# A change to a kernel

A Trainium2 kernel in raw Bass. Each change is traced through the code before it is run; then its result is given, and at the end why.

## The inputs

From the reference program:

~~~python
kernel_name = 'mk_xattn_ffn_d4_seqx_r8_8037a9'
~~~

The reference program's inputs, by name, type and shape:

~~~text
x: float32 [32, 56, 128]
ctx_768: float32 [32, 1500, 96]
mask_BxS2_bf1: bool [32, 1500]
L0_xattn_Wq: float32 [128, 128]
L0_xattn_bq: float32 [128]
L0_xattn_Wkv: float32 [256, 96]
L0_xattn_bkv: float32 [256]
L0_xattn_Wo: float32 [128, 128]
L0_xattn_bo: float32 [128]
L0_ffn_gate_w: float32 [9, 128]
L0_ffn_dyn_gate_w: float32 [8, 64, 128]
L0_ffn_dyn_up_w: float32 [8, 64, 128]
L0_ffn_dyn_down_w: float32 [8, 128, 64]
L0_ffn_sh_gate_w: float32 [1, 256, 128]
L0_ffn_sh_up_w: float32 [1, 256, 128]
L0_ffn_sh_down_w: float32 [1, 128, 256]
L1_xattn_Wq: float32 [128, 1024]
L1_xattn_Wk: float32 [96, 1024]
L1_xattn_Wv: float32 [96, 1024]
L1_xattn_Wo: float32 [1024, 128]
L1_xattn_bo: float32 [128]
L1_ffn_router_w: float32 [4, 128, 4]
L1_ffn_router_b: float32 [4, 4]
L1_ffn_ln_g: float32 [4, 4, 128]
L1_ffn_ln_b: float32 [4, 4, 128]
L1_ffn_w1: float32 [4, 4, 128, 512]
L1_ffn_b1: float32 [4, 4, 512]
L1_ffn_w2: float32 [4, 4, 512, 128]
L1_ffn_b2: float32 [4, 4, 128]
L2_xattn_Wq: float32 [128, 128]
L2_xattn_Wk: float32 [96, 128]
L2_xattn_Wv: float32 [96, 128]
L2_xattn_Wo: float32 [128, 128]
L2_ffn_Wg: float32 [8, 128]
L2_ffn_W1: float32 [8, 256, 128]
L2_ffn_W2: float32 [8, 256, 128]
L2_ffn_W3: float32 [8, 128, 256]
L3_xattn_Wq: float32 [128, 128]
L3_xattn_bq: float32 [128]
L3_xattn_Wk: float32 [96, 128]
L3_xattn_bk: float32 [128]
L3_xattn_Wv: float32 [96, 128]
L3_xattn_bv: float32 [128]
L3_ffn_weight: float32 [128, 128]
L3_ffn_bias: float32 [128]
~~~

## The kernel

This version passes the check below. Parts that the changes do not touch are left out, as marked.

~~~python
from contextlib import ExitStack
import concourse.bass as bass
from concourse import mybir
F32 = mybir.dt.float32
F32R = mybir.dt.float32r
U8 = mybir.dt.uint8
U32 = mybir.dt.uint32
ALU = mybir.AluOpType
ACT = mybir.ActivationFunctionType
AX = mybir.AxisListType
P = 128
D = 128
B, L = 32, 56
S, C = 1500, 96
T = B * L
NT = T // P
KT, NK = 12, 125
BANKS, BK = 3, 500
GT = KT // BANKS
CR = C + 2
# ... lines 21 to 32 left out
class Stage:
# ... lines 34 to 44 left out
    def sem(self, name):
        self.sems.append(self.nc.alloc_semaphore(f"{self.name}_{name}"))
        return self.sems[-1]
def chain(eng, sem):
    count = [0]
    def link(ins):
        count[0] += 1
        ins.then_inc(sem, 1)
        eng.wait_ge(sem, count[0])
    return link
def constants(nc, g):
    with ExitStack() as ctx:
        st = Stage(nc, ctx, "const")
        cleared, dved = st.sem("cleared"), st.sem("dve")
        block = ctx.enter_context(nc.Block())
        @block.vector
        def _(dve):
# ... lines 62 to 64 left out
            link(dve.memset(g.xnt[:, T:T + 2 * PAIR], 0.0))
            link(dve.memset(g.half[:], -0.5))
        @block.gpsimd
        def _(pool):
# ... lines 69 to 72 left out
            pool.iota(g.iota8[:], [[1, 8]], base=0, channel_multiplier=0,
                      allow_small_or_imprecise_dtypes=True).then_inc(cleared, 1)
            pool.wait_ge(cleared, 5)
            pool.affine_select(out=g.ident[:], in_=g.ident[:], compare_op=ALU.not_equal, fill=1.0, base=0,
                               pattern=[[-1, P]], channel_multiplier=1).then_inc(cleared, 1)
            pool.affine_select(out=g.tri[:], in_=g.tri[:], compare_op=ALU.is_ge, fill=0.0, base=0,
                               pattern=[[1, P]], channel_multiplier=-1).then_inc(cleared, 1)
            def band(tile, cols, width, n):
                pool.affine_select(out=tile, in_=tile, compare_op=ALU.is_ge, fill=0.0, base=0,
                                   pattern=[[-width, cols]], channel_multiplier=1).then_inc(cleared, 1)
                pool.wait_ge(cleared, n + 1)
                pool.affine_select(out=tile, in_=tile, compare_op=ALU.is_ge, fill=0.0, base=width - 1,
# ... lines 85 to 87 left out
def context_prep(nc, g, ctx_d, mask_d, ctx_t):
    with ExitStack() as ctx:
# ... lines 90 to 94 left out
        loaded = [st.sem(f"loaded{n}") for n in range(2)]
        stored = [st.sem(f"stored{n}") for n in range(2)]
        mask_in, mask_done, mask_out = st.sem("mask_in"), st.sem("mask_done"), st.sem("mask_out")
        turned, kept = st.sem("turned"), st.sem("kept")
# ... lines 99 to 117 left out
        @block.tensor
        def _(pe):
            def pair(i, first):
                for h in range(2):
                    pe.wait_ge(loaded[h], 32 * (i + 1))
                    for k in range(BANKS):
                        if not first:
                            pe.wait_ge(kept, 6 * i + 3 * h + k - 5)
                        for q in range(GT):
                            m = pe.transpose(ps[3 * h + k][0:C, q * NK:(q + 1) * NK], nat[:, h, k * GT + q, :],
                                             g.ident[0:NK, 0:NK])
                        m.then_inc(turned, 1)
            pair(0, True)
            for i in range(1, NP):
                pair(i, False)
        @block.vector
        def _(dve):
            dve.wait_ge(mask_in, 16)
            dve.tensor_scalar(maskf[:].rearrange("b (t p) -> b t p", t=KT),
                              mask8[:].rearrange("b (p t) -> b t p", t=KT), -1.0, None, ALU.add
                              ).then_inc(mask_done, 1)
            dve.wait_ge(mask_done, 1)
            dve.tensor_scalar(maskf[:], maskf[:], BIG, None, ALU.mult).then_inc(mask_done, 1)
            def pair(i, first):
                for h in range(2):
                    for k in range(BANKS):
                        dve.wait_ge(turned, 6 * i + 3 * h + k + 1)
                        if not first and k == 0:
                            dve.wait_ge(stored[h], 16 * i)
                        dve.tensor_copy(tr[0:C, h, k * BK:(k + 1) * BK], ps[3 * h + k][0:C, 0:BK]).then_inc(kept, 1)
            pair(0, True)
            for i in range(1, NP):
                pair(i, False)
        @block.scalar
        def _(act):
            for i in range(0, NP):
                for h in range(2):
                    act.wait_ge(kept, 6 * i + 3 * h + 3)
                    act.dma_start(ctx_t[bass.ds(2 * i + h, 1), 0:C, :].rearrange("o r s -> (o r) s"), tr[:, h, :]
# ... lines 157 to 163 stand in the diff
        xc, sq = xn, st.sb("sq", [P, NT, D])
        mu, var, rstd = st.sb("mu", [P, NT]), st.sb("var", [P, NT]), st.sb("rstd", [P, NT])
        psa = [st.ps(f"psa{n}", [P, 4, P]) for n in range(4)]
        psb = [st.ps(f"psb{n}", [P, 4, P]) for n in range(4)]
        turned, mixed, dved, powed, back, varred, normed, kept, centred, squared = (st.sem(x) for x in (
            "turned", "mixed", "dved", "powed", "back", "varred", "normed", "kept", "centred", "squared"))
        groups = [(n, 4 * n, min(4 * n + 4, NT)) for n in range(4)]
        block = ctx.enter_context(nc.Block())
        def bc(x, a, b):
            return x[:, a:b].rearrange("p (t o) -> p t o", o=1).broadcast_to([P, b - a, D])
        if prefetch is not None:
            @block.sync
            def _(sp):
                prefetch(sp)
        @block.tensor
        def _(pe):
            for n, a, b in groups if addt is not None else ():
                for t in range(a, b):
                    m = pe.transpose(psa[n][:, t - a, :], addt[:, t * P:(t + 1) * P], g.ident[:])
                m.then_inc(turned, 1)
            for n, a, b in groups if norm else ():
                pe.wait_ge(normed, n + 1)
                for t in range(a, b):
                    m = pe.transpose(psb[n][:, t - a, :], xn[:, t, :], g.ident[:])
                m.then_inc(back, 1)
        @block.vector
        def _(dve):
            link = chain(dve, dved)
            def variance(link, n, a, b):
                dve.wait_ge(squared, n + 1)
                link(dve.tensor_reduce(var[:, a:b], sq[:, a:b, :], AX.X, ALU.add))
                dve.tensor_scalar(var[:, a:b], var[:, a:b], 1.0 / D, EPS, ALU.mult, ALU.add).then_inc(varred, 1)
            for n, a, b in groups:
                v = base[:, a:b, :]
                if plus is not None:
                    hid, gs = plus
                    dve.wait_ge(turned, n + 1)
                    for t in range(a, b):
                        dve.scalar_tensor_tensor(hid[:, t, :], hid[:, t, :], gs[:, t:t + 1], psa[n][:, t - a, :],
                                                 ALU.mult, ALU.add).then_inc(mixed, 1)
                    dve.wait_ge(mixed, b)
                    link(dve.tensor_tensor(v, v, hid[:, a:b, :], ALU.add))
                elif addt is not None:
                    dve.wait_ge(turned, n + 1)
                    link(dve.tensor_tensor(v, v, psa[n][:, 0:b - a, :], ALU.add))
                if norm:
                    link(dve.tensor_reduce(mu[:, a:b], v, AX.X, ALU.add))
                    link(dve.tensor_scalar(mu[:, a:b], mu[:, a:b], 1.0 / D, None, ALU.mult))
                    dve.tensor_tensor(xc[:, a:b, :], v, bc(mu, a, b), ALU.subtract).then_inc(centred, 1)
                    if n > 0:
                        variance(link, *groups[n - 1])
            if norm:
                variance(link, *groups[-1])
            for n, a, b in groups if norm else ():
                dve.wait_ge(powed, n + 1)
# ... lines 219 to 227 stand in the diff
                act.wait_ge(centred, n + 1)
                act.activation(sq[:, a:b, :], xc[:, a:b, :], ACT.Square).then_inc(squared, 1)
            for n, a, b in groups if norm else ():
                act.wait_ge(back, n + 1)
                act.activation(xnt[:, a * P:b * P].rearrange("p (t c) -> p t c", c=P), psb[n][:, 0:b - a, :],
                               ACT.Copy).then_inc(kept, 1)
def attend_turned(nc, g, name, ctx_t, masked, ob, wk, wq3, bq3, wv, wo6):
    quads, qd = 4, P // 4
    ur, hr = 2 * L, HEADS // 2 * L
    units, groups = hr // ur, 3
    gw = 3 * L
    kr = 3 * qd + (1 if masked else 0)
    kt = 4 * qd
    parts = 4 if masked else 3
    halves, total = 4 * NP, 2 * NP
    dve_sets, pool_sets = 15 if masked else 13, 4
    turns = ("T0 T1 T2 X0 T3 T4 X1 T5 T6 X2 T7 T8 T9 T10 T11", "T0 X0 T1 T2 X1 T3 T4 X2 T5 T6 T7 T8 T9 T10 T11")
    where = {(hf, x[0], int(x[1:])): p for hf in range(2) for p, x in enumerate(turns[hf].split())}
    with ExitStack() as ctx:
        st = Stage(nc, ctx, name + "m")
        raw = st.sb("raw", [CO, 2, S])
        k_hi, k_lo = st.sb("k_hi", [P, S], F32R), st.sb("k_lo", [P, S], F32R)
        ks = st.sb("ks", [kt, 2, quads, S], F32R)
        qf, qp = st.sb("qf", [3 * qd, TC]), st.sb("qp", [3 * qd, TC], F32R)
        qs = st.sb("qs", [P, 2, HEADS * L], F32R)
        vals = st.sb("vals", [NK, 2, KT, 2 * groups, qd])
        prob_t = st.sb("prob_t", [NK, 3, 4, hr])
        bank_max, neg_max = st.sb("bank_max", [ur, 2, units, BANKS]), st.sb("neg_max", [ur, 2, units])
        shift, at_unit = st.sb("shift", [ur, 2, units, 8], F32R), st.sb("at_unit", [qd, units])
        own, ones_at, mine3 = st.sb("own", [P, quads]), st.sb("ones_at", [P, 3]), st.sb("mine3", [P, 3])
        sel = st.sb("sel", [P, P])
        o_sb, own_o = st.sb("o_sb", [P, 2, 3 * gw]), st.sb("own_o", [P, 3 * gw])
        av_sum, rec = st.sb("av_sum", [P, gw]), st.sb("rec", [P, gw])
        av = st.sb("av", [P, 2 * groups, 2, L])
        ps_s = st.ps("ps_s", [P, BANKS, 512])
        ring = [st.ps(f"ring{n}", [P, 512]) for n in range(3)]
        ps_o, ps_m = st.ps("ps_o", [P, 512]), st.ps("ps_m", [P, 512])
        raw_in = [st.sem(f"raw_in{h}") for h in range(2)]
        keys_in = [st.sem(f"keys_in{n}") for n in range(quads)]
        (prepared, filled, k_made, high_made, k_kept, v_made, v_kept, q_made, q_biased, q_rounded, q_split,
         picked, scored, maxed, combined, max_high, max_split, shift_made, shifted, turned, exped, summed, o_kept,
         den_made, inverted, own_made, paired, reduced, av_made, projected, out_kept) = (st.sem(x) for x in (
# ... lines 270 to 280 left out
        def pairs(eng, half):
            for h in range(1, 4):
                half(-1, h)
            for h in range(4):
                half(0, h)
            for i in range(1, NP - 2):
                for h in range(4):
                    half(i, h)
            for i in (NP - 2, NP - 1):
                for h in range(4):
                    half(i, h)
            half(NP, 0)
            half(NP, 1)
        @block.sync
        def _(sp):
# ... lines 296 to 315 left out
            def half(i, h):
# ... lines 317 to 329 left out
            pairs(sp, half)
# ... lines 331 to 335 left out
        def _(pool):
# ... lines 337 to 381 left out
            def half(i, h):
# ... lines 383 to 401 left out
            pairs(pool, half)
        @block.tensor
        def _(pe):
# ... lines 405 to 509 left out
            def queries(i):
# ... lines 511 to 513 left out
                for x in range(quads):
                    r = pe.matmul(ps_m[0:3 * qd, x * PAIR:(x + 1) * PAIR], wq3[:, x, :],
                                  g.xnt[:, bass.ds(j * PAIR, PAIR)], start=True, stop=True)
# ... lines 517 to 525 left out
            def half(i, h):
# ... lines 527 to 552 left out
            pairs(pe, half)
        @block.vector
        def _(dve):
# ... lines 556 to 607 left out
            def half(i, h):
# ... lines 609 to 656 left out
            pairs(dve, half)
        @block.scalar
        def _(act):
# ... lines 660 to 693 left out
            def out(i):
                act.wait_ge(projected, i)
                act.activation(g.addt[:, bass.ds((i - 1) * PAIR, PAIR)], ps_m[:, 0:PAIR], ACT.Identity,
                               bias=ob[:, 0:1]).then_inc(out_kept, 1)
            def half(i, h):
# ... lines 699 to 716 left out
            pairs(act, half)
def attend_heads(nc, g, name, ctx_d, ctx_t, ob, a_w, vo):
# ... lines 719 to 727 left out
    with ExitStack() as ctx:
        st = Stage(nc, ctx, name + "m")
        cxt = st.sb("cxt", [C, 2, 2, S], F32R)
# ... lines 731 to 736 left out
        on_t = [st.sb("on_t", [C, 2, width]), g.xn[0:C, :, :].rearrange("p t d -> p (t d)").rearrange(
# ... lines 738 to 741 left out
        keys_in = [st.sem(f"keys_in{h}") for h in range(2)]
        (vals_in, keys_high, keys_low, vals_high, vals_low, scored, bank_maxed, maxed, exped, added, denned, divided, turned,
         high, low, summed, o_kept, q_made, q_high, q_kept, projected, out_kept) = (st.sem(x) for x in (
# ... lines 745 to 766 left out
        def _(sp):
            def load_keys(n, b):
                sp.dma_start(cxt[:, b, 1, :].bitcast(F32), ctx_t[bass.ds(n, 1), 0:C, :].rearrange("o r s -> (o r) s")
# ... lines 770 to 790 left out
        def _(pool):
# ... lines 792 to 797 left out
            def split_keys(n, i, b, c):
                at = slice(c * BK, (c + 1) * BK)
                pool.wait_ge(keys_in[b], 16 * (i + 1))
                split(cxt[:, b, 1, at].bitcast(F32), cxt[:, b, 0, at], cxt[:, b, 1, at], keys_high, keys_low, 3 * n + c + 1)
# ... lines 802 to 831 left out
        def _(pe):
            def queries(i, q):
# ... lines 834 to 838 left out
                for h in range(hq):
                    m = pe.matmul(ps_q[0:C, h * PAIR:(h + 1) * PAIR], a_w[:, q * hq + h, 0:C],
                                  g.xnt[:, bass.ds(i * PAIR, PAIR)], start=True, stop=True)
                m.then_inc(q_made, 1)
            def scores(i, u, b):
# ... lines 844 to 849 left out
                for k in range(BANKS):
# ... lines 851 to 853 left out
                    for n, (part, w) in enumerate(((qhi, 0), (qhi, 1), (qlo, 0))):
                        m = pe.matmul(ps_s[:, k, 0:BK], part[:, b, h, rows], cxt[:, h, w, keys], start=(n == 0),
# ... lines 856 to 959 left out
        def _(act):
# ... lines 961 to 967 left out
                    act.activation(prob[:, s, k * BK:(k + 1) * BK], ps_s[:, k, 0:BK], ACT.Exp,
                                   bias=neg_max[:, s:s + 1], accum_out=bank_den[:, s, k:k + 1]).then_inc(exped, 1)
            def high_part(i, u):
                v = nu * i + u
                done = 6 * i + free_at[u]
                if up(done):
                    act.wait_ge(summed, done)
                for k in range(BANKS):
                    act.wait_ge(turned, BANKS * v + k + 1)
                    act.activation(prob_t[:, 0, k * GT:(k + 1) * GT, place[u], :],
                                   ps_t[k][0:NK, :].rearrange("p (t r) -> p t r", t=GT), ACT.Copy).then_inc(high, 1)
            def keep_sums(i, h, x, b):
                n = 2 * i + h
                act.wait_ge(summed, 3 * n + x + 1)
                if h == 0 and x == 0 and up(i - 1):
                    act.wait_ge(projected, i - 1)
                m, k = members[x][0], len(members[x])
                act.activation(on_t[b][:, h, m * P:(m + k) * P], ps_o[0:C, 0:k * P], ACT.Copy).then_inc(o_kept, 1)
            def out(i):
                act.wait_ge(projected, i + 1)
                act.activation(g.addt[:, bass.ds(i * PAIR, PAIR)], ps_q[:, 0:PAIR], ACT.Identity,
                               bias=ob[:, 0:1]).then_inc(out_kept, 1)
            def step(i, u, b):
                if live(i, u, 0):
                    exps(i, u)
                if u in pieces:
                    d, h, x, _, last = pieces[u]
                    if last == KT and among(i + d, NP):
                        keep_sums(i + d, h, x, b if d == 0 else 1 - b)
                if projects(i, u):
                    out(i - 1)
                if live(i, u, 1):
                    high_part(*((i, u - 1) if u > 0 else (i - 1, nu - 1)))
            rounds(act, step)
RING = 4
class HeldContext:
    def __init__(self, stage, ctx_d, ctx_t):
        self.cxt = stage.sb("cxt", [CR, RING, 2, S])
# ... lines 1006 to 1012 stand in the diff
    def load_natural(self, sp, v):
        for rows in SPLIT:
            sp.dma_start(self.cn[rows, v % RING, :, :], self.ctx_v[rows, 2 * v:2 * v + 2, :]
                         ).then_inc(self.natural_in[v % RING], 16)
    def load_first(self, sp):
        for v in range(RING):
            self.load_turned(sp, v)
            self.load_natural(sp, v)
def attention(nc, g, name, ctx_d, ctx_t, heads, kc, scale, loads, turns, masked, q_bias, mask_row, vo_direct, held=None):
    hc = heads // kc
    by_values = heads == HEADS and kc == 1
    with ExitStack() as outer:
        so = Stage(nc, outer, name)
        if by_values:
            wk, wv = so.sb("wk", [CO, P]), so.sb("wv", [CO, P])
            wq3, cb = so.sb("wq3", [P, 4, 96]), so.sb("bq3", [96, 4])
            wo6 = so.sb("wo6", [P, 6, D])
        else:
            a_w = so.sb("a", [P, heads, CR])
            vo = so.sb("vo", [CO, heads, D])
            cb = so.sb("cb", [CR, heads])
        ob = so.sb("ob", [P, 1])
        with ExitStack() as ctx:
            st = Stage(nc, ctx, name + "w")
            buf = {n: st.sb(n, shape) for n, shape, _ in loads}
            if not by_values:
                wkm, wvm = st.sb("wkm", [P, heads, CR]), st.sb("wvm", [P, heads, CO])
            ps = [st.ps(f"ps{n}", [P, 512]) for n in range(8)]
            cleared, loaded, made, kept, mixed = (st.sem(x) for x in ("cleared", "loaded", "made", "kept", "masked"))
            if by_values:
                rep = st.sb("rep", [P, 4, 4, P // 4])
                rep6 = st.sb("rep6", [P, 6, 4, P // 4])
                tile = dict(buf, cb=cb, ob=ob)
            else:
                tile = dict(buf, wkm=wkm, wvm=wvm, a=a_w, vo=vo, cb=cb, ob=ob)
            clears = [(tile[n][:], v) for n, v in masked["clear"]]
            if mask_row and not by_values:
                clears += [(cb[C:CR, :], 1.0), (cb[C:CO, :], 0.0)]
# ... lines 1051 to 1055 left out
            for k in range(0 if by_values else kc):
                for h0 in range(0, hc, hg):
                    a, b = k * hc + h0, k * hc + h0 + hg
                    jobs.append((lambda k=k: tile["wq"][:, k, :], lambda a=a, b=b: wkm[:, a:b, :], D, hg * CR,
                                 lambda a=a, b=b: a_w[:, a:b, :], scale))
            if q_bias and not by_values:
                for h in range(heads):
                    jobs.append((lambda h=h: wkm[:, h, :], lambda: tile["bq"][:, 0:1], CR, 1,
# ... lines 1064 to 1089 left out
            def _(pe):
                pe.wait_ge(loaded, 16 * len(moves))
                for n, (lhs, rhs, rows, cols, _, _) in enumerate(jobs):
# ... lines 1093 to 1096 left out
                    if rhs is None:
# ... lines 1098 to 1104 left out
            def _(dve):
# ... lines 1106 to 1110 left out
                for n, (_, _, rows, cols, dst, sc) in enumerate(jobs):
                    if n == nturn:
# ... lines 1113 to 1126 left out
                        for q, (dst_w, src_w, w) in enumerate(() if by_values else ((wkm, "wkT", CR), (wvm, "wvT", CO))):
# ... lines 1128 to 1156 left out
        with ExitStack() as ctx:
            st = Stage(nc, ctx, name + "m")
            cxt, cn = held.cxt, held.cn.rearrange("p v n (t c) -> p v n t c", t=KT)
            qs = st.sb("qs", [CR, 2, slots, width])
# ... lines 1161 to 1164 left out
            on = st.sb("on", [P, 2, CO])
# ... lines 1166 to 1169 left out
            (ones_set, scored, bank_maxed, maxed, exped, turned, kept_dve, kept_act, summed, added, denned, normed,
             o_turned, o_kept, q_made, q_kept, projected, out_kept) = (st.sem(x) for x in (
                 "ones_set", "scored", "bank_maxed", "maxed", "exped", "turned", "kept_dve", "kept_act", "summed",
                 "added", "denned", "normed", "o_turned", "o_kept", "q_made", "q_kept", "projected", "out_kept"))
            block = ctx.enter_context(nc.Block())
            def sequences(u):
                u %= nu
                return [2 * u, 2 * u + 1]
            peel = -(-4 // nu)
            behind = 1 + 3 // nu
            def steps(eng, step):
                for i in range(peel):
                    for u in range(nu):
                        step(i, u)
                for i in range(peel, ng - 1):
                    for u in range(nu):
                        step(i, u)
                for u in range(nu):
                    step(ng - 1, u)
                for u in range(4):
                    step(ng, u)
            def live(i, u, lag):
                return not isinstance(i, int) or 0 <= nu * i + u - lag < total
            def later(i, u, lag):
                return not isinstance(i, int) or nu * i + u - lag > 0
            @block.sync
            def _(sp):
                for v in range(RING, total):
                    sp.wait_ge(scored, BANKS * (v - RING + 1))
                    held.load_turned(sp, v)
                    sp.wait_ge(summed, v - RING + 1)
                    held.load_natural(sp, v)
                for r in range(RING):
                    sp.wait_ge(held.turned_in[r], 16 * (total // RING))
                    sp.wait_ge(held.natural_in[r], 32 * (total // RING))
            @block.tensor
            def _(pe):
                def queries(i):
                    if i > 0:
                        pe.wait_ge(q_kept, i)
                    if i > 3:
                        pe.wait_ge(out_kept, i - 3)
                    pe.matmul(ps_q[0:CR, 0:tg], a_w[:, 0, :], g.xnt[:, bass.ds(i * tg, tg)], start=True, stop=True
# ... lines 1213 to 1218 stand in the diff
                    for k in range(BANKS):
                        if later(i, u, 0):
                            pe.wait_ge(exped, BANKS * (v - 1) + k + 1)
                        keys = slice(k * BK, (k + 1) * BK)
                        for x, h in enumerate(sequences(u)):
                            m = pe.matmul(ps_s[x * width:(x + 1) * width, k, 0:BK], qs[:, i % 2, h, :],
                                          cxt[:, v % RING, x, keys], start=True, stop=True)
                        m.then_inc(scored, 1)
                def turn(i, u, k):
                    v = nu * i + u
                    pe.wait_ge(exped, BANKS * v + k + 1)
                    if k < 2:
                        if later(i, u, 0):
                            pe.wait_ge(*((kept_dve, 2 * v) if k == 0 else (kept_act, v)))
                    else:
                        pe.wait_ge(kept_dve, 2 * v + 1)
                    for q in range(GT):
                        t = k * GT + q
                        m = pe.transpose(ps_t[(BANKS * u + k) % 2][0:NK, q * P:(q + 1) * P],
                                         prob[:, u % 2, t * NK:(t + 1) * NK], g.ident[:])
                    m.then_inc(turned, 1)
                def sums(i, u):
                    v = nu * i + u
                    pe.wait_ge(kept_dve, 2 * v + 2)
                    pe.wait_ge(kept_act, v + 1)
                    pe.wait_ge(held.natural_in[v % RING], 32 * (v // RING + 1))
                    if later(i, u, 0):
                        pe.wait_ge(normed, v)
                    for t in range(KT):
                        for n, h in enumerate(sequences(u)):
                            at = slice(n * width, (n + 1) * width)
                            m = pe.matmul(ps_o[at, 0:C], prob_t[:, u % 2, t, at], cn[:, v % RING, n, t, :],
                                          start=(t == 0), stop=(t == KT - 1))
                    m.then_inc(summed, 1)
                def o_turn(i, u):
                    v = nu * i + u
                    pe.wait_ge(normed, v + 1)
                    if later(i, u, 0):
                        pe.wait_ge(o_kept, v)
# ... lines 1258 to 1284 left out
            def _(dve):
                def queries(i):
                    dve.wait_ge(q_made, i + 1)
                    dve.tensor_tensor(qs[:, i % 2, :, 0:L], ps_q[0:CR, 0:tg].rearrange("p (b c) -> p b c", b=slots),
                                      cb[:, 0:1].rearrange("p (b c) -> p b c", b=1).broadcast_to([CR, slots, L]), ALU.add
# ... lines 1290 to 1298 left out
                    dve.tensor_reduce(neg_max[:, s:s + 1], bank_max[:, s, :], AX.X, ALU.max, negate=True
                                      ).then_inc(maxed, 1)
                def keep(i, u, k):
                    v = nu * i + u
                    dve.wait_ge(turned, BANKS * v + k + 1)
                    if later(i, u, 1):
                        dve.wait_ge(summed, v - 1)
                    dve.tensor_copy(prob_t[:, u % 2, k * GT:(k + 1) * GT, :],
                                    ps_t[(BANKS * u + k) % 2][0:NK, :].rearrange("p (t r) -> p t r", t=GT)
                                    ).then_inc(kept_dve, 1)
                def denominator(i, u):
                    s = u % 2
                    v = nu * i + u
                    dve.wait_ge(exped, BANKS * (v + 1))
                    if later(i, u, 1):
                        dve.wait_ge(normed, v - 1)
                    dve.tensor_reduce(den[:, s:s + 1], bank_den[:, s, :], AX.X, ALU.add).then_inc(added, 1)
                    dve.wait_ge(added, v + 1)
                    dve.reciprocal(den[:, s:s + 1], den[:, s:s + 1]).then_inc(denned, 1)
                def normalise(i, u):
                    s = u % 2
                    v = nu * i + u
                    dve.wait_ge(summed, v + 1)
                    dve.wait_ge(denned, v + 1)
                    if later(i, u, 1):
                        dve.wait_ge(o_turned, v - 1)
                    dve.tensor_scalar(on[:, s, 0:C], ps_o[:, 0:C], den[:, s:s + 1], None, ALU.mult
                                      ).then_inc(normed, 1)
                def step(i, u):
                    if live(i, u, 0):
                        maxima(i, u)
                    if live(i, u, 1):
                        keep(i, u - 1, 0)
                        keep(i, u - 1, 1)
                    if live(i, u, 1):
                        denominator(i, u - 1)
                    if live(i, u, 2):
                        normalise(i, u - 2)
                    if u == 0 and i + 1 < ng:
# ... lines 1338 to 1345 stand in the diff
            def _(act):
                def exps(i, u):
                    s = u % 2
                    v = nu * i + u
                    act.wait_ge(maxed, v + 1)
                    if later(i, u, 1):
                        act.wait_ge(turned, BANKS * (v - 1))
                        act.wait_ge(added, v - 1)
                    for k in range(BANKS):
                        act.activation(prob[:, s, k * BK:(k + 1) * BK], ps_s[:, k, 0:BK], ACT.Exp,
                                       bias=neg_max[:, s:s + 1], accum_out=bank_den[:, s, k:k + 1]).then_inc(exped, 1)
                def keep(i, u):
                    v = nu * i + u
                    act.wait_ge(turned, BANKS * (v + 1))
                    if later(i, u, 1):
                        act.wait_ge(summed, v - 1)
                    act.activation(prob_t[:, u % 2, 2 * GT:KT, :],
                                   ps_t[(BANKS * u + 2) % 2][0:NK, :].rearrange("p (t r) -> p t r", t=GT),
                                   ACT.Copy).then_inc(kept_act, 1)
                def o_keep(i, u):
                    v = nu * i + u
                    act.wait_ge(o_turned, v + 1)
                    if u % nu == 0 and (not isinstance(i, int) or v > 0):
                        act.wait_ge(projected, i + u // nu)
                    flat = on_t[:].rearrange("p b c -> p (b c)")
                    act.activation(flat[:, u % nu * P:(u % nu + 1) * P], ps_r[0:CO, 0:P], ACT.Copy
                                   ).then_inc(o_kept, 1)
                def out(i):
                    act.wait_ge(projected, i + 1)
                    act.activation(g.addt[:, bass.ds(i * tg, tg)], ps_q[:, 0:tg], ACT.Identity,
                                   bias=ob[:, 0:1]).then_inc(out_kept, 1)
                def step(i, u):
                    if live(i, u, 0):
                        exps(i, u)
                    if (u - 4) % nu == nu - 1 and live(i, u, 4):
                        out(i + (u - 4) // nu)
                    if live(i, u, 3):
                        o_keep(i, u - 3)
# ... lines 1384 to 1394 left out
def logits(nc, g, name, xt, experts, w_dram, b_dram, w_turned, out):
    with ExitStack() as ctx:
# ... lines 1397 to 1399 left out
        loaded, turned, kept, made, done = (st.sem(x) for x in ("loaded", "turned", "kept", "made", "done"))
        n_in = 1 + (b_dram is not None)
        block = ctx.enter_context(nc.Block())
        @block.sync
        def _(sp):
            if b_dram is not None:
# ... lines 1406 to 1409 left out
        def _(pe):
# ... lines 1411 to 1414 left out
            for t in range(NT):
                if b_dram is not None:
                    pe.matmul(psl[:, t, :], g.ones[0:1, :], bias[:], start=True, stop=False)
                m = pe.matmul(psl[:, t, :], xt[:, t * P:(t + 1) * P], w[:], start=b_dram is None, stop=True)
# ... lines 1419 to 1429 left out
        one = g.ident[0:experts, e:e + copies].rearrange("e (c o) -> e c o", o=1).broadcast_to([experts, copies, width])
        ins = act.activation(cols, one, ACT.Copy)
    return ins
def turn_weights(nc, g, name, experts, src, dst, runs, pick_r):
    with ExitStack() as ctx:
        st = Stage(nc, ctx, name)
        ps = [st.ps(f"ps{n}", [P, 512]) for n in range(4)]
        cleared, made, high, kept, picked = (st.sem(x) for x in ("cleared", "made", "high", "kept", "picked"))
# ... lines 1438 to 1463 left out
def route_mixer(nc, g, full, gw):
    with ExitStack() as ctx:
# ... lines 1466 to 1475 left out
        dved, asked, exped, masked, counted = (st.sem(x) for x in ("dved", "asked", "exped", "masked", "counted"))
# ... lines 1477 to 1571 left out
def route_top2(nc, g, name, lg, experts, of_probs, w, wsum):
    with ExitStack() as ctx:
# ... lines 1574 to 1578 left out
        dved, asked, exped = st.sem("dved"), st.sem("asked"), st.sem("exped")
        block = ctx.enter_context(nc.Block())
        @block.vector
        def _(dve):
# ... lines 1583 to 1613 left out
            if wsum is not None:
# ... lines 1615 to 1620 left out
def raw_weights(stage, packs, up_srcs, down_srcs):
    raw = [stage.sb(f"raw{n}", [P, packs, D]) for n in range(2)] + [stage.sb("raw2", [P, packs * P])]
    loaded = stage.sem("raw_in")
# ... lines 1624 to 1630 left out
def gated_mlp(nc, g, name, packs, raw, loaded, n_in, pick, experts, gwt):
    with ExitStack() as outer:
        so = Stage(nc, outer, name)
        wg, wu, wd = ([so.sb(f"{n}{part}", [P, packs, D], F32R) for part in ("hi", "lo")] for n in ("wg", "wu", "wd"))
        with ExitStack() as ctx:
            st = Stage(nc, ctx, name + "w")
            ps = [st.ps(f"ps{n}", [P, 512]) for n in range(8)]
            made, high, kept = st.sem("made"), st.sem("high"), st.sem("kept")
# ... lines 1639 to 1658 left out
        with ExitStack() as ctx:
# ... lines 1660 to 1667 left out
            (x_high, x_low, gated, made, silued, upped, weighted, h_high, h_low, added, kept) = (st.sem(x) for x in (
# ... lines 1669 to 1704 left out
            def _(act):
                for c in range(NC):
                    at = slice(c * TC, (c + 1) * TC)
                    act.activation(xh[:, at], g.xnt[:, at], ACT.Copy).then_inc(x_high, 1)
# ... lines 1709 to 1711 left out
                def out(c):
                    act.wait_ge(added, packs * (c + 1))
                    act.activation(g.addt[:, bass.ds(c * TC, TC)], ps_y[:, 0:TC], ACT.Copy).then_inc(kept, 1)
# ... lines 1715 to 1738 left out
            def _(dve):
                for c in range(NC):
                    at = slice(c * TC, (c + 1) * TC)
                    dve.wait_ge(x_high, c + 1)
                    dve.tensor_tensor(xl[:, at], g.xnt[:, at], xh[:, at].bitcast(F32), ALU.subtract).then_inc(x_low, 1)
# ... lines 1744 to 1759 left out
def moe_front(nc, g, m, hid, hid_t, gs, rw, rb, router_in, gw, gwt, pick_r, w1, w2, w1s, w2s, loaded):
    first = m == 0
    with ExitStack() as ctx:
        st = Stage(nc, ctx, f"m{m}n")
        xc, sq = g.xn, st.sb("sq", [P, NT, D])
# ... lines 1765 to 1771 left out
        (turned, mixed, raw_turned, raw_kept, scored, biased, rows_made, dved, centred, squared, varred, powed, normed,
         back, kept, asked, exped, ranked, gated, gate_turned, gate_high, gate_low, cleared, picked, w_high,
         w_low) = (st.sem(x) for x in (
             "turned", "mixed", "raw_turned", "raw_kept", "scored", "biased", "rows_made", "dved", "centred",
             "squared", "varred", "powed", "normed", "back", "kept", "asked", "exped", "ranked", "gated",
             "gate_turned", "gate_high", "gate_low", "cleared", "picked", "w_high", "w_low"))
        groups = [(n, 4 * n, min(4 * n + 4, NT)) for n in range(4)]
# ... lines 1779 to 1784 left out
        def _(pe):
# ... lines 1786 to 1790 left out
            for n, a, b in groups if not first else ():
                for t in range(a, b):
                    r = pe.transpose(psa[n][:, (t - a) * P:(t - a + 1) * P], g.addt[:, t * P:(t + 1) * P], g.ident[:])
# ... lines 1794 to 1809 left out
            for n, a, b in groups:
                pe.wait_ge(normed, n + 1)
                for t in range(a, b):
                    r = pe.transpose(psb[n][:, t - a, :], g.xn[:, t, :], g.ident[:])
# ... lines 1814 to 1820 left out
        def _(dve):
# ... lines 1822 to 1845 left out
            for n, a, b in groups:
                dve.wait_ge(powed, n + 1)
                dve.tensor_tensor(g.xn[:, a:b, :], xc[:, a:b, :], bc(rstd, a, b), ALU.mult).then_inc(normed, 1)
# ... lines 1849 to 1879 left out
        def _(pool):
            for n, a, b in groups:
                pool.wait_ge(varred, n + 1)
                pool.tensor_tensor(rstd[:, a:b], var[:, a:b], g.half[:, a:b], ALU.pow).then_inc(powed, 1)
# ... lines 1884 to 1887 left out
        def _(act):
# ... lines 1889 to 1918 left out
            for n, a, b in groups:
                act.wait_ge(back, n + 1)
                act.activation(g.xnt[:, a * P:b * P].rearrange("p (t c) -> p t c", c=P), psb[n][:, 0:b - a, :],
# ... lines 1922 to 1928 left out
def moe_layer(nc, g, name, w1s, w2s, b1, b2, lng, lnb, gwt, pick_r, prefetch):
    with ExitStack() as ctx:
# ... lines 1931 to 1937 left out
        scaled, x_high, x_low, upped, gelued, h_high, h_low, summed, spread_, wkept, yed, added = (
            st.sem(x) for x in ("scaled", "x_high", "x_low", "upped", "gelued", "h_high", "h_low", "summed", "spread",
                                "wkept", "yed", "added"))
        block = ctx.enter_context(nc.Block())
        if prefetch is not None:
            @block.sync
            def _(sp):
                prefetch(sp)
# ... lines 1946 to 2010 left out
        def _(dve):
            def scale(c, e, first):
# ... lines 2013 to 2015 left out
                dve.tensor_scalar(xe[:, e % 2, :], g.xnt[:, bass.ds(c * TC, TC)], lng[:, e:e + 1], lnb[:, e:e + 1],
# ... lines 2017 to 2022 left out
            def add(c, e):
                m = 4 * c + e
                dve.wait_ge(summed, 4 * (m + 1))
                out = g.addt[:, bass.ds(c * TC if e >= 0 else c * TC - TC, TC)]
# ... lines 2027 to 2056 left out
def mx_linear(nc, g, w_d, b_d):
    with ExitStack() as ctx:
# ... lines 2059 to 2061 left out
        loaded, dved, quantised = st.sem("loaded"), st.sem("dved"), st.sem("quantised")
        turned, kept, made, done = st.sem("turned"), st.sem("kept"), st.sem("made"), st.sem("done")
# ... lines 2064 to 2074 left out
        def _(dve):
# ... lines 2076 to 2098 left out
            s, scale, v = quantise(g.xn[:], NT)
# ... lines 2100 to 2111 left out
        def _(pe):
            pe.wait_ge(quantised, 1)
            for n in range(4):
                for q in range(4 * n, min(4 * n + 4, NT)):
                    m = pe.transpose(ps[n][:, (q % 4) * P:(q % 4 + 1) * P], g.xn[:, q, :], g.ident[:])
# ... lines 2117 to 2123 left out
        def _(act):
            act.wait_ge(loaded, 32)
            for c in range(NC):
                act.wait_ge(made, c + 1)
                act.activation(g.addt[:, c * TC:(c + 1) * TC], ps[c][:, 0:TC], ACT.Identity, bias=b[:, 0:1]
# ... lines 2129 to 2131 left out
def build(nc, a, out):
    with ExitStack() as ctx:
        st = Stage(nc, ctx, "g")
        g = Globals()
        g.x, g.xn = st.sb("x", [P, NT, D]), st.sb("xn", [P, NT, D])
        g.xnt, g.addt = st.sb("xnt", [D, T + 2 * PAIR]), st.sb("addt", [D, T])
        g.ident, g.ones, g.tri = st.sb("ident", [P, P]), st.sb("ones", [P, P]), st.sb("tri", [P, P])
        g.hm8, g.hm64, g.iota8 = st.sb("hm8", [P, 16]), st.sb("hm64", [P, 2]), st.sb("iota8", [P, 8])
        g.half = st.sb("half", [P, NT])
        g.zeros = st.sb("zeros", [P, 16])
        ctx_t = nc.dram_tensor("ctx_t", [B, CR, S], F32, kind="Internal").ap()
        constants(nc, g)
        with ExitStack() as c2:
            s2 = Stage(nc, c2, "load")
            loaded = s2.sem("loaded")
# ... lines 2147 to 2153 left out
        renorm(nc, g, "n0", g.x)
# ... lines 2155 to 2157 left out
        def attention_0():
# ... lines 2159 to 2165 left out
            attend("a0", heads=HEADS, kc=1, scale=8.0 ** -0.5,
                   loads=[("wkT", [P, 1, CR], moves_k), ("wvT", [P, 1, CO], moves_v),
# ... lines 2168 to 2173 left out
        def ffn_0():
            with ExitStack() as c2:
# ... lines 2176 to 2185 left out
                renorm(nc, g, "n1", g.x, g.addt, prefetch=load)
                logits(nc, g, "f0l", g.xnt, 9, f["gate_w"], None, False, lg[:])
# ... lines 2188 to 2190 left out
            renorm(nc, g, "n2", g.x, g.addt)
        def attention_1():
# ... lines 2193 to 2199 left out
            attend("a1", heads=HEADS, kc=8, scale=64.0 ** -0.5,
                   loads=[("wkT", [P, 8, CR], []), ("wvT", [P, 8, CO], []), ("wq", [P, 8, D], []),
# ... lines 2202 to 2209 left out
        def ffn_1():
            with ExitStack() as c2:
# ... lines 2212 to 2220 left out
                router_in, layer_in = s2.sem("router_in"), [s2.sem(f"layer{m}_in") for m in range(4)]
# ... lines 2222 to 2232 left out
                def load_first(sp):
                    with nc.allow_non_contiguous_dma(reason="the router's few columns"):
                        sp.dma_start(rb[:], f["router_b"].rearrange("m e -> e m")).then_inc(router_in, 16)
                        sp.dma_start(rw[:], f["router_w"].rearrange("m d e -> d m e")).then_inc(router_in, 16)
                    load_layer(sp, 0)
                renorm(nc, g, "n3", g.x, g.addt, xn=hid, xnt=hid_t, prefetch=load_first)
                for m in range(4):
                    moe_front(nc, g, m, hid, hid_t, gs, rw[:, m, :], rb[:, m:m + 1], router_in, gw, gwt, pick_r,
                              w1[:, m], w2[:, m], w1s, w2s, layer_in[m])
                    moe_layer(nc, g, f"m{m}f", w1s, w2s, b1[:, m], vecs[:, m, 0], vecs[:, m, 1], vecs[:, m, 2], gwt,
                              pick_r, (lambda sp, m=m: load_layer(sp, m + 1)) if m < 3 else None)
                renorm(nc, g, "n4", g.x, g.addt, plus=(hid, gs))
        def attention_2():
            w = {k: a["L2_xattn_" + k] for k in ("Wq", "Wk", "Wv", "Wo")}
            attend("a2", heads=HEADS, kc=1, scale=8.0 ** -0.5,
                   loads=[("wkT", [P, 1, CR], []), ("wvT", [P, 1, CO], []), ("wq", [P, 1, D], []),
                          ("wk_raw", [C, P], [(lambda t: t[:], w["Wk"])]),
                          ("wv_raw", [C, P], [(lambda t: t[:], w["Wv"])]),
                          ("wq_raw", [D, P], [(lambda t: t[:], w["Wq"])]),
                          ("wo", [P, 1, D], [(lambda t: t[:, 0, :], w["Wo"])])],
                   turns=[(lambda t: t["wk_raw"][:], P, C, lambda t: t["wkT"][:, 0, 0:C]),
                          (lambda t: t["wv_raw"][:], P, C, lambda t: t["wvT"][:, 0, 0:C]),
                          (lambda t: t["wq_raw"][:], P, D, lambda t: t["wq"][:, 0, :])],
                   masked={"clear": [("wkT", 0.0), ("wvT", 0.0), ("cb", 0.0), ("ob", 0.0)], "direct": []},
                   q_bias=False, mask_row=True, vo_direct=False)
        def ffn_2():
            with ExitStack() as c2:
                s2 = Stage(nc, c2, "f2")
                lg, gw, gwt = s2.sb("lg", [P, NT, 8]), s2.sb("gw", [P, NT, 8]), s2.sb("gwt", [LOW + 8, T], F32R)
                pick_r = s2.sb("pick_r", [LOW + 8, 2048], F32R)
                f = {k: a["L2_ffn_" + k] for k in ("Wg", "W1", "W2", "W3")}
                fl = lambda x: x.rearrange("e i d -> (e i) d")
                raw, load, loaded, n_in = raw_weights(
                    s2, 16, [(0, 0, 16, fl(f["W1"])), (1, 0, 16, fl(f["W2"]))], [(0, 16, f["W3"])])
                renorm(nc, g, "n5", g.x, g.addt, prefetch=load)
                logits(nc, g, "f2l", g.xnt, 8, f["Wg"], None, False, lg[:])
                route_top2(nc, g, "f2r", lg[:], 8, False, gw[:], None)
                turn_weights(nc, g, "f2t", 8, gw, gwt, [(0, 0, 256, 8)], pick_r)
                gated_mlp(nc, g, "f2m", 16, raw, loaded, n_in, pick_r, 8, gwt)
        def attention_3():
# ... lines 2273 to 2279 stand in the diff
                              ("wq_raw", [D, P], [(lambda t: t[:], w["Wq"])]),
                              ("bq", [P, 1], [(lambda t: t[:], col(w["bq"]))])],
                       turns=[(lambda t: t["wk_raw"][:], P, C, lambda t: t["wkT"][:, 0, 0:C]),
                              (lambda t: t["wq_raw"][:], P, D, lambda t: t["wq"][:, 0, :])],
                       masked={"clear": [("wkT", 0.0), ("ob", 0.0)],
                               "direct": [("vo", lambda t: t[0:C, 0, :], w["Wv"]),
                                          ("vo", lambda t: t[C:CO, 0, :], w["bv"].rearrange("(o e) -> o e", o=1))]},
                       q_bias=True, mask_row=False, vo_direct=True, held=held)
            renorm(nc, g, "n7", g.x, g.addt)
        def ffn_3():
            mx_linear(nc, g, a["L3_ffn_weight"], a["L3_ffn_bias"])
            renorm(nc, g, "n8", g.x, g.addt, norm=False)
        for sub in (attention_0, ffn_0, attention_1, ffn_1, attention_2, ffn_2, attention_3, ffn_3):
            sub()
        with ExitStack() as c2:
            s2 = Stage(nc, c2, "store")
            stored = s2.sem("stored")
            with nc.Block() as block:
                @block.sync
                def _(sp):
                    sp.dma_start(out.rearrange("b l d -> (b l) d").rearrange("(t p) d -> p t d", p=P), g.x[:]
                                 ).then_inc(stored, 16)
                    sp.wait_ge(stored, 16)
_INS = ["x", "ctx_768", "mask_BxS2_bf1", "L0_xattn_Wq", "L0_xattn_bq", "L0_xattn_Wkv", "L0_xattn_bkv", "L0_xattn_Wo",
        "L0_xattn_bo", "L0_ffn_gate_w", "L0_ffn_dyn_gate_w", "L0_ffn_dyn_up_w", "L0_ffn_dyn_down_w",
        "L0_ffn_sh_gate_w", "L0_ffn_sh_up_w", "L0_ffn_sh_down_w", "L1_xattn_Wq", "L1_xattn_Wk", "L1_xattn_Wv",
        "L1_xattn_Wo", "L1_xattn_bo", "L1_ffn_router_w", "L1_ffn_router_b", "L1_ffn_ln_g", "L1_ffn_ln_b", "L1_ffn_w1",
        "L1_ffn_b1", "L1_ffn_w2", "L1_ffn_b2", "L2_xattn_Wq", "L2_xattn_Wk", "L2_xattn_Wv", "L2_xattn_Wo",
        "L2_ffn_Wg", "L2_ffn_W1", "L2_ffn_W2", "L2_ffn_W3", "L3_xattn_Wq", "L3_xattn_bq", "L3_xattn_Wk",
        "L3_xattn_bk", "L3_xattn_Wv", "L3_xattn_bv", "L3_ffn_weight", "L3_ffn_bias"]
def kernel(**inputs):
    import numpy as _np
    import concourse.bacc as _bacc
    from concourse import mybir as _mybir
    from concourse.bass_utils import run_bass_kernel_spmd as _run
    nc = _bacc.Bacc("TRN2", target_bir_lowering=False, num_devices=1)
    arrays, args = {}, {}
    for name in _INS:
# ... lines 2318 to 2326 left out
~~~

## The check

Each version is built for the chip and then run in the instruction-level simulator with its race detector on. The run must end, and the outputs must be finite and agree with the reference within bounds. A version can fail by a data race, a semaphore race, a deadlock, NaN or inf, wrong values, a read of memory that it has not written, or a refusal by the build. The simulator fills memory that was never written with NaN and refuses most reads of bytes that still belong to an earlier tile.

## Change 1, to the kernel above

~~~diff
--- before.py
+++ after.py
@@ -157,7 +157,7 @@
                                   ).then_inc(stored[h], 16)
             for h in range(2):
                 act.wait_ge(stored[h], 16 * NP)
-def renorm(nc, g, name, base, addt=None, plus=None, norm=True, xn=None, xnt=None, prefetch=None):
+def renorm(nc, g, name, base, addt=None, plus=None, norm=True, xn=None, xnt=None, prefetch=None, held=None):
     xn, xnt = g.xn if xn is None else xn, g.xnt if xnt is None else xnt
     with ExitStack() as ctx:
         st = Stage(nc, ctx, name)
@@ -219,9 +219,15 @@
                 dve.tensor_tensor(xn[:, a:b, :], xc[:, a:b, :], bc(rstd, a, b), ALU.mult).then_inc(normed, 1)
         @block.gpsimd
         def _(pool):
+            if held is not None:
+                held.set_ones(pool, 0)
+                pool.wait_ge(held.ones_set, 1)
             for n, a, b in groups if norm else ():
                 pool.wait_ge(varred, n + 1)
                 pool.tensor_tensor(rstd[:, a:b], var[:, a:b], g.half[:, a:b], ALU.pow).then_inc(powed, 1)
+            if held is not None:
+                pool.wait_ge(powed, len(groups))
+                held.set_ones(pool, 1)
         @block.scalar
         def _(act):
             for n, a, b in groups if norm else ():
@@ -1006,7 +1012,11 @@
         self.cn = stage.sb("cn", [NK, RING, 2, KT * C])
         self.turned_in = [stage.sem(f"turned_in{r}") for r in range(RING)]
         self.natural_in = [stage.sem(f"natural_in{r}") for r in range(RING)]
+        self.ones_set = stage.sem("ones_set")
         self.ctx_t, self.ctx_v = ctx_t, ctx_d.rearrange("b (p t) c -> p b (t c)", t=KT)
+    def set_ones(self, pool, half):
+        pool.memset(self.cxt[C:CR, 2 * half:2 * half + 2, :, :].rearrange("p v n s -> p (v n s)"), 1.0
+                    ).then_inc(self.ones_set, 1)
     def load_turned(self, sp, v):
         sp.dma_start(self.cxt[0:C, v % RING, :, :], self.ctx_t[2 * v:2 * v + 2, 0:C, :].rearrange("o r s -> r o s")
                      ).then_inc(self.turned_in[v % RING], 16)
@@ -1213,6 +1223,8 @@
                               ).then_inc(q_made, 1)
                 def scores(i, u):
                     v = nu * i + u
+                    if v == 0:
+                        pe.wait_ge(held.ones_set, 2)
                     pe.wait_ge(held.turned_in[v % RING], 16 * (v // RING + 1))
                     if u == 0:
                         pe.wait_ge(q_kept, i + 1)
@@ -1338,8 +1350,7 @@
                         queries(i + 1)
                 dve.memset(qs[:], 0.0).then_inc(ones_set, 1)
                 dve.memset(on[:, :, C:CO], 1.0).then_inc(ones_set, 1)
-                dve.memset(cxt[C:CR, :, :, :].rearrange("p v n s -> p (v n) s"), 1.0).then_inc(ones_set, 1)
-                dve.wait_ge(ones_set, 3)
+                dve.wait_ge(ones_set, 2)
                 queries(0)
                 steps(dve, step)
             @block.scalar
@@ -2273,7 +2284,7 @@
             w = {k: a["L3_xattn_" + k] for k in ("Wq", "bq", "Wk", "bk", "Wv", "bv")}
             with ExitStack() as c2:
                 held = HeldContext(Stage(nc, c2, "a3x"), ctx_d, ctx_t)
-                renorm(nc, g, "n6", g.x, g.addt, prefetch=held.load_first)
+                renorm(nc, g, "n6", g.x, g.addt, prefetch=held.load_first, held=held)
                 attend("a3", heads=1, kc=1, scale=1.0,
                        loads=[("wkT", [P, 1, CR], [(lambda t: t[:, 0, C:C + 1], col(w["bk"]))]), ("wq", [P, 1, D], []),
                               ("wk_raw", [C, P], [(lambda t: t[:], w["Wk"])]),
~~~

### Trace

1. The diff, hunk by hunk.
- `renorm` gains a parameter `held=None`.
- In `renorm`'s Pool body, `held.set_ones(pool, 0)` and a wait `ones_set >= 1` come before the `pow` loop. A wait `powed >= len(groups)` and `set_ones(pool, 1)` come after it.
- `HeldContext` gains a semaphore `ones_set` and a method that memsets `cxt[C:CR, 2*half:2*half+2]` to 1.0.
- In `attention`, PE `scores` gains a wait `held.ones_set >= 2` when `v == 0`.
- The DVE in `attention` loses its memset of `cxt[C:CR]`, and its wait drops from 3 to 2.
- The call of `renorm` "n6" passes `held=held`.

2. Signature and call. `held` defaults to None, so the other printed `renorm` calls run the Pool body as before. For "n6", `held = HeldContext(...)` is built on the line before the call, so the object and its `cxt` exist. `norm` keeps its default True there, so the `pow` loop does run.

3. First Pool memset: operand and legality.
- `cxt` is `[CR, RING, 2, S]` = [98, 4, 2, 1500] fp32.
- `cxt[96:98, 0:2]` is 2 partitions starting at 96, with v = 0..1, n = 0..1, s = 0..1499.
- The merge `p v n s -> p (v n s)` is over full inner dims, so it is contiguous: 2*2*1500 = 6000 elements, offsets 0..5999 of the 12000-element row.
- The start partition 96 is a quadrant boundary.
- The tile is SBUF, allocated by `stage.sb`; the Trainium skill's GPSIMD page lists memset among that engine's operations and bars only PSUM. Nothing here is in PSUM.

4. Do the two halves cover what the removed line covered? Half 0 writes slots 0..1 and half 1 writes slots 2..3, offsets 6000..11999. RING is 4, so the union is the whole of `cxt[C:CR, :, :, :]`, the operand of the deleted DVE memset, with the same value 1.0. No slot is left as NaN.

5. Does a DMA touch the same bytes? `load_first` runs in the same block on SP, concurrently with the Pool. `load_turned` writes `self.cxt[0:C, v % RING, :, :]`, partitions 0..95. The memset writes 96..97. `load_natural` writes `cn`, a different tile. The partitions are disjoint, and the later reloads at `v >= RING` write 0..95 as well, so the ones persist through all ring turns.

6. Pool semaphore values, by hand.
- The first memset takes `held.ones_set` 0 -> 1 on completion; the Pool then waits for 1. Only that increment has been issued at this point, so only it can meet the wait.
- Loop n = 0..3: wait `varred >= 1, 2, 3, 4`, then `pow` increments `powed` to 1, 2, 3, 4.
- The new wait `powed >= 4` needs all four `pow` completions, with `groups` of length 4. No other printed line increments `powed`.
- Then half 1 takes `ones_set` 1 -> 2.

Is there a cycle? `varred` comes from DVE `variance`, which waits on `squared` from ACT, which waits on `centred` from DVE; none of these waits for `ones_set` or for the later Pool memset. The first memset only delays the first `pow`. The chain ends.

7. GPSIMD core ordering. The skill warns that consecutive Pool instructions do not order different Q7 cores. The memset writes partitions 96..97, and each `pow` reads `var`, `half` and writes `rstd`, which are other tiles. The second memset's bytes are disjoint from the first's. No Pool instruction reads what a neighbour wrote, and the neighbours are separated by semaphore waits anyway.

8. The space question. `cxt` keeps its shape; only one semaphore is added, `a3x_ones_set`. `attention`'s own semaphore comes from a Stage named `name + "m"`, so the names differ. One more semaphore is used; whether the pool is close to full cannot be formed from the printed lines, since `Stage`'s exit is left out.

9. PE side. `scores` reads `cxt[:, v % RING, x, keys]`, all 98 partitions. `v = nu * i + u`, and `steps` passes plain integers from `range`, so `v == 0` holds only for `i = 0, u = 0`. There PE waits for `held.ones_set >= 2`. That takes both increments, because the total is exactly 2. Every later `scores` call sits behind that wait on the same PE queue, so v = 1, a middle v and the last one are covered too: slots 2 and 3, first read at v = 2 and 3, were written by half 1, which count 2 includes.

Could the wait be met by different increments? The total is 2 and the threshold is 2, so no subset serves. `held.ones_set` belongs to the Stage on `c2`, which encloses both `renorm` and `attend`, so it is still live when PE waits.

10. What went with the removed DVE memset? Formerly PE was covered through `wait_ge(ones_set, 3)`, `queries(0)`, and then PE's `q_kept` wait. The `cxt` part is replaced by step 9. The remaining increments on the local `ones_set` are two: `qs[:]` to 0.0 and `on[:, :, C:CO]` to 1.0. The wait `>= 2` needs both, and then `queries(0)` writes `qs[..., 0:L]`, ordered after the zero fill. `on` is written by `normalise` in columns `0:C` and by the memset in `C:CO`; PE's `o_turn` waits on `normed`, which the DVE increments after that wait. Both covers remain.

Might an unprinted line still wait for 3 on the local semaphore? Lines 1258 to 1284 are left out; no printed line waits on it elsewhere.

11. Are other `attention` calls hit by `held.ones_set`? The passing code already reads `held.cxt` unconditionally in that stage, so this path runs only with a real `held`. The dispatch inside `attend` is left out, but a2's and a1's loops have their own function, `attend_heads`.

12. Do the old bytes of `cxt` matter? The memset is now earlier than before, in "n6" rather than in the attention stage. The tile's space is already held then, since `load_first` DMAs write into the same tile in that very block. Between "n6" and the attention stage, the weight stage allocates its own buffers while `cxt` remains allocated, so nothing overwrites the ones.

13. Weighing. The riskiest new access is PE's read of rows 96..97 at the first score, written by another engine in an earlier block; `pe.wait_ge(held.ones_set, 2)` closes it, and the Pool's `wait_ge(held.ones_set, 1)` keeps the two increments distinct. DVE and Pool sharing a port can only cost time. What is left is the unseen lines: a leftover wait for 3 or a semaphore shortage. The forecast is that the version passes.

Verdict before the run: it passes the check (chance of passing: 92 in 100).

### Result

The version passed the check. It also gave the right result on a Trainium2 chip.

## Why change 1 passed

A near version failed with a data race:

~~~text
RaceCondition: Serialization hazard (Pool instruction with Q7 core 0 writing SBUF partitions 96-111 then Pool instruction with Q7 core 6 writing SBUF partitions 96-111): the earlier instruction is Pool instruction #2145 and engine Pool is only synchronized with Pool instructions through #2144 when the current instruction issues; two Q7 cores both reading, or both writing, the same 16 SBUF partitions at the same time can corrupt data and hang the Pool engine (seen on trn2 hardware). Make the Pool engine wait for the earlier instruction's completion before it issues the current one.
Earlier instruction:
[cut]
~~~

From that version to this one:

~~~diff
--- before.py
+++ after.py
@@ -222,8 +222,10 @@
             if held is not None:
                 held.set_ones(pool, 0)
+                pool.wait_ge(held.ones_set, 1)
             for n, a, b in groups if norm else ():
                 pool.wait_ge(varred, n + 1)
                 pool.tensor_tensor(rstd[:, a:b], var[:, a:b], g.half[:, a:b], ALU.pow).then_inc(powed, 1)
             if held is not None:
+                pool.wait_ge(powed, len(groups))
                 held.set_ones(pool, 1)
         @block.scalar
~~~

The easiest place to break is the Pool queue in `renorm`. `set_ones` writes `self.cxt[C:CR, ...]`, partitions 96 and 97, so its cores are counted from start partition 96 and core 0 writes there. The `pow` on `rstd[:, a:b]` starts at partition 0, so core 6 serves partitions 96-111.

The rule comes from the message: two Q7 cores both reading, or both writing, the same 16 partitions at one time can corrupt data and hang the engine. The tiles need not overlap. The GPSIMD page adds that consecutive Pool instructions are no barrier between cores.

The near version lacked both Pool waits. Its message has core 0 writing first, then core 6, which likely names the first memset and the first `pow`. `pool.wait_ge(held.ones_set, 1)` makes the Pool engine wait for the memset's completion. `pool.wait_ge(powed, len(groups))` does the same, with value 4, before the second memset, where core 6 comes first. A version with only one of the waits is not shown.

For data, the two halves cover slots 0..1 and 2..3, and PE's `pe.wait_ge(held.ones_set, 2)` needs both increments before the first score.

The trace in hindsight. Step 9 closed the reads of the ones correctly. Step 7 reached the Pool risk but only partly.

Step 7 false: "the neighbours are separated by semaphore waits anyway". Between one `pow` and the next there is only the DVE's `varred` wait, no wait on the earlier `pow`; those share the start partition, hence the cores. It also judged by disjoint tiles, which does not answer the partition hazard.

Step 13 false: the wait for 1 "keeps the two increments distinct". The total is 2 and PE waits for 2, so PE needs no such help; the wait orders the cores.

Steps 8, 10, 11 and 13 left doubts on unseen lines; the pass shows no shortage or stuck wait. Step 11 is false on a2: `heads=HEADS, kc=1` makes `by_values` true, so `wk`, `wq3`, `wv` and `wo6` are built, which `attend_turned` takes, and not the `a_w` and `vo` of `attend_heads`.

Step 6's "No other printed line increments `powed`" overlooks the `.then_inc(powed, 1)` in `moe_front`; that `powed` is another stage's semaphore, so the count of 4 holds.

To carry over. When a Pool instruction is added beside others with a different start partition, work out which Q7 core serves each group of 16 partitions. If two cores both write one group, even in different tiles, look for a Pool wait on the earlier instruction's completion.
